# A change to a kernel

A Trainium2 kernel in raw Bass. Each change is traced through the code before it is run; then its result is given, and at the end why.

## The inputs

From the reference program:

~~~python
kernel_name = 'mk_adj_preln_d1_adj_r2_957e18'
_drawn_inputs = setup_inputs
def setup_inputs(seed: int=0):
    np.random.seed(seed)
    _w = jnp.asarray
    def _rec_inputs():
        import jax
        import jax.numpy as jnp
        _gk = jax.random.key(seed)
        x = -0.0002928 + 1 * jax.random.normal(jax.random.fold_in(_gk, 1), (16, 512, 256), jnp.float32)
        _a = jax.random.bernoulli(jax.random.fold_in(_gk, 2), 0.015625, (512, 512))
        _af = _a.astype(jnp.float32)
        adj = _af
        return (x, adj)
    x, adj = _rec_inputs()
    def _L0_gnn_setup():
        import jax, jax.numpy as jnp
        import numpy as np
        B, N, D, H = (4, 1024, 256, 8)
        HD = D // H
        key = jax.random.key(seed)
        ks = jax.random.split(key, 10)
        x = jax.random.normal(ks[0], (B, N, D), dtype=jnp.float32)
        adj = (jax.random.uniform(ks[1], (N, N)) < 0.1).astype(jnp.float32)
        s = 1.0 / np.sqrt(D)
        Wq = jax.random.normal(ks[2], (D, D), dtype=jnp.float32) * s
        Wk = jax.random.normal(ks[3], (D, D), dtype=jnp.float32) * s
        Wv = jax.random.normal(ks[4], (D, D), dtype=jnp.float32) * s
        Wo = jax.random.normal(ks[5], (D, D), dtype=jnp.float32) * s
        bq = jnp.zeros((D,), jnp.float32)
        bk = jnp.zeros((D,), jnp.float32)
        bv = jnp.zeros((D,), jnp.float32)
        bo = jnp.zeros((D,), jnp.float32)
        return {'x': x, 'adj': adj, 'Wq': Wq, 'bq': bq, 'Wk': Wk, 'bk': bk, 'Wv': Wv, 'bv': bv, 'Wo': Wo, 'bo': bo}
    _L0_gnn_all = _L0_gnn_setup()
    _L0_gnn_in = {k: v for k, v in _L0_gnn_all.items() if k in ('Wq', 'bq', 'Wk', 'bk', 'Wv', 'bv', 'Wo', 'bo')}
    del _L0_gnn_all
    return {'x': x, 'adj': adj, 'L0_gnn_Wq': _L0_gnn_in['Wq'], 'L0_gnn_bq': _L0_gnn_in['bq'], 'L0_gnn_Wk': _L0_gnn_in['Wk'], 'L0_gnn_bk': _L0_gnn_in['bk'], 'L0_gnn_Wv': _L0_gnn_in['Wv'], 'L0_gnn_bv': _L0_gnn_in['bv'], 'L0_gnn_Wo': _L0_gnn_in['Wo'], 'L0_gnn_bo': _L0_gnn_in['bo']}
def setup_inputs(seed=0):
    import zlib
    import numpy as np
    out = dict(_drawn_inputs(seed))
    spreads = {'L0_gnn_bq': (0.0, 0.724),
     'L0_gnn_bk': (0.0, 0.8),
     'L0_gnn_bv': (0.0, 0.1),
     'L0_gnn_bo': (0.0, 0.1)}
    factors = {}
    for name, (base, spread) in spreads.items():
        noise = np.random.default_rng([zlib.crc32(name.encode()), seed]).standard_normal(out[name].shape)
        drawn = base * np.exp(spread * noise) if base else spread * noise
        out[name] = jnp.asarray(drawn.astype(out[name].dtype))
    for name, factor in factors.items():
        out[name] = (out[name] * factor).astype(out[name].dtype)
    return out
~~~

## The kernel

This version passes the check below.

~~~python
import math
from contextlib import ExitStack
import concourse.bass as bass
from concourse import mybir
HEADS = 8
EPS = 1e-5
MASKED = 1e9
MASK_UNIT = 625.0
MASK_SCALE = -1600000.0
def gnn_attention(nc, x, adj, Wq, bq, Wk, bk, Wv, bv, Wo, bo, out):
    fp32 = mybir.dt.float32
    fp32r = mybir.dt.float32r
    ALU = mybir.AluOpType
    ACT = mybir.ActivationFunctionType
    B, N, D = x.shape
    P = 128
    HD = D // HEADS
    TT = N // P
    DT = D // P
    G = P // HD
    GROUPS = DT * B
    SCALE = 1.0 / math.sqrt(HD)
    MROW = 3 * HD
    KROWS = MROW + 2 * G
    assert N == 512 and D == 256 and G == 4 and TT == 4 and DT == 2
    SLOTS = 2 * TT
    MAX_AHEAD = 6
    PV_BEHIND = 2
    FIRST_SLOT = -12
    LAST_SLOT = SLOTS * (B + 1)
    JOBS = ("k0", "q1", "k1", "v0", "v1", "o0", "o1", "q0")
    JOB_OF = (1, 1, 1, 1, 1, -1, -1, 2)
    H_AT = 4
    SUMS_BEHIND = 6
    WARM_UP = 40
    STEPS = 6
    x_tiles = x.rearrange("b (t p) d -> b p t d", p=P)
    out_tiles = out.rearrange("b (t p) d -> b p t d", p=P)
    ctx = ExitStack()
    with ctx:
        def sb(name, shape, dt=fp32):
            return ctx.enter_context(nc.sbuf_tensor(name, shape, dt))
        def sem(name):
            return ctx.enter_context(nc.semaphore(name))
        ident = sb("ident", [P, P])
        mask_diag = sb("mask_diag", [P, P], fp32r)
        ones = sb("ones", [P, HD])
        adj_raw = sb("adj_raw", [P, TT, N])
        mask = sb("mask", [P, TT, N])
        maskT = sb("maskT", [P, TT, N], fp32r)
        w_raw = {w: sb(f"w{w}_raw", [P, DT, D]) for w in "qkvo"}
        w_hi = {w: sb(f"w{w}_hi", [P, DT, D], fp32r) for w in "qkv"}
        w_lo = {w: sb(f"w{w}_lo", [P, DT, D], fp32r) for w in "qkv"}
        b_col = {w: sb(f"b{w}_col", [P, DT]) for w in "qkv"}
        bv_wide = sb("bv_wide", [P, DT, P])
        bo_row = sb("bo_row", [P, D])
        c_row = sb("c_row", [P, D])
        pick = sb("pick", [2 * G, G, P])
        x_in = sb("x_in", [P, TT, D])
        stats = sb("stats", [P, TT, 6])
        mean_var = sb("mean_var", [P, TT, 2])
        var_eps = sb("var_eps", [P, TT])
        minus_half = sb("minus_half", [P, TT])
        rs_guess = sb("rs_guess", [P, TT])
        rs_square = sb("rs_square", [P, TT])
        rs_error = sb("rs_error", [P, TT])
        rs_factor = sb("rs_factor", [P, TT])
        rstd = sb("rstd", [P, TT])
        normed = sb("normed", [P, TT, D])
        hT_hi = [sb(f"hT_hi{i}", [P, DT, N], fp32r) for i in range(2)]
        hT_lo = [sb(f"hT_lo{i}", [P, DT, N], fp32r) for i in range(2)]
        parts = [sb(f"parts{g}", [P, 4, N], fp32r) for g in range(DT)]
        part_hi = {f"{w}{g}": parts[g][:, i, :] for g in range(DT) for w, i in (("q", 0), ("k", 3))}
        part_lo = {f"{w}{g}": parts[g][:, i, :] for g in range(DT) for w, i in (("q", 1), ("k", 2))}
        stacks = [sb(f"stacks{g}", [P, 2, G, N], fp32r) for g in range(DT)]
        v_sb = [sb(f"v_sb{i}", [P, TT, D]) for i in range(2)]
        masked_out = [sb(f"masked_out{i}", [P, N]) for i in range(2)]
        row_max = [sb(f"row_max{g}", [P, TT, G]) for g in range(DT)]
        max_cols = [sb(f"max_cols{g}", [P, TT, P // (2 * TT), 2]) for g in range(DT)]
        max_rows = [sb(f"max_rows{g}", [P, P]) for g in range(DT)]
        probsT = [sb(f"probsT{k}", [P, G, N]) for k in range(TT)]
        sums = [sb(f"sums{g}", [P, G, N]) for g in range(DT)]
        log_sum = sb("log_sum", [P, N])
        inv_sum = sb("inv_sum", [P, N])
        attn_raw = sb("attn_raw", [P, N])
        attnT = [[sb(f"attnT{i}{g}", [P, N]) for g in range(DT)] for i in range(2)]
        y = sb("y", [P, TT, D])
        def bank(name):
            return ctx.enter_context(nc.psum_tensor(name, [P, N], fp32))
        ps_max = [bank(f"ps_max{j}") for j in range(G)]
        ps_prob = [bank(f"ps_prob{i}") for i in range(2)]
        ps_attn = bank("ps_attn")
        ps_job = bank("ps_job")
        loaded = {n: sem(f"loaded_{n}") for n in ("Wq", "Wk", "Wv", "Wo", "bqk", "bv", "bo", "adj")}
        ident_ready = sem("ident_ready")
        consts_ready = sem("consts_ready")
        pick_ready = sem("pick_ready")
        pick_stacked = sem("pick_stacked")
        scaled_ready = sem("scaled_ready")
        bias_ready = sem("bias_ready")
        mask_ready = sem("mask_ready")
        diag_ready = sem("diag_ready")
        split_hi_ready = sem("split_hi_ready")
        weights_ready = sem("weights_ready")
        adj_turned = sem("adj_turned")
        maskT_ready = sem("maskT_ready")
        bv_wide_ready = sem("bv_wide_ready")
        c_done = sem("c_done")
        c_ready = sem("c_ready")
        x_loaded = sem("x_loaded")
        x_first = [sem(f"x_first{t}") for t in range(TT)]
        res_loaded = sem("res_loaded")
        stats_ready = sem("stats_ready")
        mean_var_ready = sem("mean_var_ready")
        rs_step = sem("rs_step")
        normed_ready = sem("normed_ready")
        res_ready = sem("res_ready")
        h_done = [sem(f"h_done{d}") for d in range(DT)]
        h_hi_ready = [sem(f"h_hi_ready{d}") for d in range(DT)]
        h_taken = [sem(f"h_taken{d}") for d in range(DT)]
        job_done = {j: sem(f"job_done_{j}") for j in JOBS}
        job_hi = {j: sem(f"job_hi_{j}") for j in JOBS if j[0] in "qk"}
        job_taken = {j: sem(f"job_taken_{j}") for j in JOBS}
        stacked = [[sem(f"stacked{g}_{j}") for j in range(G)] for g in range(DT)]
        max_done = sem("max_done")
        max_taken = sem("max_taken")
        max_hi_ready = sem("max_hi_ready")
        max_lo_ready = sem("max_lo_ready")
        max_turned = sem("max_turned")
        max_rows_ready = sem("max_rows_ready")
        max_stacked = [sem(f"max_stacked{g}") for g in range(DT)]
        seeded = sem("seeded")
        scores_done = sem("scores_done")
        probs_ready = sem("probs_ready")
        added = sem("added")
        attn_done = sem("attn_done")
        sums_done = sem("sums_done")
        attn_taken = sem("attn_taken")
        log_ready = sem("log_ready")
        inv_ready = sem("inv_ready")
        attn_ready = sem("attn_ready")
        stored = sem("stored")
        def wait(eng, s, value):
            if value > 0:
                eng.wait_ge(s, value)
        def has(b):
            return 0 <= b < B
        def has_group(n):
            return 0 <= n < GROUPS
        def job_at(s):
            if s < FIRST_SLOT:
                return None, 0
            b, f = divmod(s, SLOTS)
            j = JOBS[f]
            b += JOB_OF[f]
            return (j, b) if has(b) else (None, 0)
        def job_before(s):
            for at in range(s - 1, FIRST_SLOT - 1, -1):
                j, b = job_at(at)
                if j:
                    return j, b
            return None, 0
        def by_matrix(q):
            return q % 2 == 1 or q == 0
        def seeds(q):
            return sum(not by_matrix(i) for i in range(q + 1))
        def group_summed(s):
            n, k = divmod(s - SUMS_BEHIND, TT)
            return n if k == 0 and has_group(n) else None
        def half_h(s):
            b, d = s // SLOTS + 2, s % SLOTS - H_AT
            return (b, d) if 0 <= d < DT and has(b) else None
        def group_maxima(s):
            n, k = divmod(s + 2, TT)
            return n if k == 0 and has_group(n) else None
        def adds(n, k, j):
            return (n * (TT - 1) + k - 1) * G + j + 1
        block = ctx.enter_context(nc.Block())
        @block.sync
        def _(sp):
            for t in range(TT):
                sp.dma_start(x_in[:, t, :], x_tiles[0][:, t, :]).then_inc(x_first[t], 16)
            def load_weight(w, src):
                sp.dma_start(w_raw[w][:, :, :], src.rearrange("(t p) n -> p t n", p=P)).then_inc(loaded["W" + w], 16)
            load_weight("q", Wq)
            load_weight("k", Wk)
            for w, src in (("q", bq), ("k", bk)):
                sp.dma_start(b_col[w][:, :], src.rearrange("(t p) -> p t", p=P),
                             allow_slow_non_contiguous=True).then_inc(loaded["bqk"], 16)
            sp.dma_start(adj_raw[:, :, :], adj.rearrange("(t p) k -> p t k", p=P)).then_inc(loaded["adj"], 16)
            load_weight("o", Wo)
            sp.dma_start(b_col["v"][:, :], bv.rearrange("(t p) -> p t", p=P),
                         allow_slow_non_contiguous=True).then_inc(loaded["bv"], 16)
            sp.dma_start(bo_row[:, :], bo.partition_broadcast(P)).then_inc(loaded["bo"], 16)
            load_weight("v", Wv)
            sp.wait_ge(pick_ready, 3)
            for g in range(DT):
                for k in range(TT):
                    sp.dma_start(stacks[g][MROW:KROWS, 1, :, k * P:(k + 1) * P].bitcast(fp32),
                                 pick[:, :, :]).then_inc(pick_stacked, 16)
            def load_x(b):
                wait(sp, normed_ready, b * TT)
                sp.dma_start(x_in[:, :, :], x_tiles[b]).then_inc(x_loaded, 16)
            def stack_up(n):
                b, g = divmod(n, DT)
                wait(sp, scores_done, (n - 1) * TT * G)
                wait(sp, job_taken[f"q{g}"], b + 1)
                wait(sp, job_taken[f"k{g}"], b + 1)
                for j in range(G):
                    for r, (a, z, step) in enumerate(((0, 4, 3), (0, 3, 2), (1, 4, 2))):
                        row_tile, head = slice(r * HD, (r + 1) * HD), slice(j * HD, (j + 1) * HD)
                        sp.dma_start(stacks[g][row_tile, :, j, :].bitcast(fp32),
                                     parts[g][head, a:z:step, :].bitcast(fp32)).then_inc(stacked[g][j], 16)
            def stack_maxima(n):
                g = n % DT
                wait(sp, max_rows_ready, n + 1)
                wait(sp, scores_done, (n - 1) * TT * G)
                for t in range(TT):
                    block_t = slice(t * P, (t + 1) * P)
                    rows = max_rows[g][t * P // TT:t * P // TT + 2 * G, :]
                    sp.dma_start(stacks[g][MROW:KROWS, 0, :, block_t].bitcast(fp32),
                                 rows.unsqueeze(1).to_broadcast([2 * G, G, P])).then_inc(max_stacked[g], 16)
            def load_residual(b):
                wait(sp, stored, 32 * b)
                sp.dma_start(y[:, :, :], x_tiles[b]).then_inc(res_loaded, 16)
            def store(b, n):
                wait(sp, job_taken[f"o{n}"], b + 1)
                tiles = slice(2 * n, 2 * n + 2)
                sp.dma_start(out_tiles[b][:, tiles, :], y[:, tiles, :]).then_inc(stored, 16)
            load_x(1)
            for b in range(-1, B + 1):
                if has_group(2 * b + 1):
                    stack_up(2 * b + 1)
                    stack_maxima(2 * b + 1)
                if has(b + 3):
                    load_x(b + 3)
                if has_group(2 * b + 2):
                    stack_up(2 * b + 2)
                if has(b - 1):
                    store(b - 1, 0)
                if has_group(2 * b + 2):
                    stack_maxima(2 * b + 2)
                if has(b - 1):
                    store(b - 1, 1)
                if has(b):
                    load_residual(b)
            sp.wait_ge(stored, 32 * B)
        @block.gpsimd
        def _(pool):
            def inverse_deviation(b):
                done = b * STEPS
                wait(pool, mean_var_ready, (b + 1) * TT)
                pool.tensor_scalar(var_eps[:, :], mean_var[:, :, 1], EPS, None, ALU.add).then_inc(rs_step, 1)
                wait(pool, rs_step, done + 1)
                pool.tensor_tensor(rs_guess[:, :], var_eps[:, :], minus_half[:, :], ALU.pow).then_inc(rs_step, 1)
                wait(pool, rs_step, done + 2)
                pool.tensor_tensor(rs_square[:, :], rs_guess[:, :], rs_guess[:, :], ALU.mult).then_inc(rs_step, 1)
                wait(pool, rs_step, done + 3)
                pool.tensor_tensor(rs_error[:, :], rs_square[:, :], var_eps[:, :], ALU.mult).then_inc(rs_step, 1)
                wait(pool, rs_step, done + 4)
                pool.tensor_scalar(rs_factor[:, :], rs_error[:, :], -0.5, 1.5, ALU.mult, ALU.add).then_inc(rs_step, 1)
                wait(pool, rs_step, done + 5)
                wait(pool, normed_ready, b * TT)
                pool.tensor_tensor(rstd[:, :], rs_guess[:, :], rs_factor[:, :], ALU.mult).then_inc(rs_step, 1)
            pool.memset(ident[:, :], 0.0).then_inc(ident_ready, 1)
            pool.wait_ge(ident_ready, 1)
            pool.affine_select(out=ident[:, :], in_=ident[:, :], compare_op=ALU.not_equal, fill=1.0,
                               base=0, pattern=[[-1, P]], channel_multiplier=1).then_inc(ident_ready, 1)
            pool.memset(minus_half[:, :], -0.5).then_inc(consts_ready, 1)
            pool.wait_ge(consts_ready, 1)
            inverse_deviation(0)
            pool.memset(ones[:, :], 1.0).then_inc(consts_ready, 1)
            for g in range(DT):
                pool.memset(max_cols[g][:, :, :, :], 0.0).then_inc(consts_ready, 1)
            pool.memset(pick[:, :, :], 0.0).then_inc(pick_ready, 1)
            for i in range(2):
                pool.wait_ge(pick_ready, i + 1)
                pool.affine_select(out=pick[:, :, :], in_=pick[:, :, :], compare_op=ALU.not_equal, fill=-1.0,
                                   base=-i, pattern=[[-2, G], [0, P]], channel_multiplier=1).then_inc(pick_ready, 1)
            pool.wait_ge(loaded["bv"], 16)
            pool.tensor_copy(bv_wide[:, :, :],
                             b_col["v"][:, :].unsqueeze(2).to_broadcast([P, DT, P])).then_inc(bv_wide_ready, 1)
            def add(n, k, j):
                g = n % DT
                wait(pool, probs_ready, (n * TT + k) * G + j + 1)
                if k == 1:
                    wait(pool, sums_done, n - 1)
                    first = probsT[0][:, j, :]
                else:
                    wait(pool, added, adds(n, k - 1, j))
                    first = sums[g][:, j, :]
                pool.tensor_tensor(sums[g][:, j, :], first, probsT[k][:, j, :], ALU.add).then_inc(added, 1)
            def residual(b):
                wait(pool, res_loaded, 16 * (b + 1))
                pool.wait_ge(c_ready, 1)
                pool.tensor_tensor(y[:, :, :], y[:, :, :],
                                   c_row[:, :].unsqueeze(1).to_broadcast([P, TT, D]), ALU.add).then_inc(res_ready, 1)
            inverse_deviation(1)
            for n in range(GROUPS):
                b, g = divmod(n, DT)
                if g == 0 and has(b + 2):
                    inverse_deviation(b + 2)
                for k in range(1, TT):
                    for j in range(G):
                        add(n, k, j)
                    if k == 1 and g == 0 and has(b - 1):
                        residual(b - 1)
            residual(B - 1)
        @block.tensor
        def _(pe):
            pe.wait_ge(ident_ready, 2)
            for _ in range(WARM_UP):
                pe.transpose(ps_job[:, :P], ident[:, :], ident[:, :])
            def quad(s):
                n, t = divmod(s + MAX_AHEAD, TT)
                if not has_group(n):
                    return
                b, g = divmod(n, DT)
                wait(pe, job_hi[f"q{g}"], b + 1)
                wait(pe, job_hi[f"k{g}"], b + 1)
                wait(pe, max_taken, (n * TT + t) * G)
                if group_summed(s - 1) is not None:
                    pe.wait_ge(log_ready, group_summed(s - 1) + 1)
                if half_h(s - 1):
                    its, d = half_h(s - 1)
                    pe.wait_ge(h_taken[d], its + 1)
                if group_maxima(s - 1) is not None:
                    pe.wait_ge(max_rows_ready, group_maxima(s - 1) + 1)
                for j in range(G):
                    rows = slice(j * HD, (j + 1) * HD)
                    mm = pe.matmul(ps_max[j][:, :], part_hi[f"q{g}"][rows, t * P:(t + 1) * P],
                                   part_hi[f"k{g}"][rows, :], start=True, stop=True)
                mm.then_inc(max_done, 1)
            def guest(s, j):
                n = (s + MAX_AHEAD) // TT
                if has_group(n):
                    wait(pe, max_taken, (s + MAX_AHEAD) * G + j + 1)
            def attend(s):
                n, k = divmod(s - PV_BEHIND, TT)
                if not has_group(n):
                    return
                b, g = divmod(n, DT)
                wait(pe, probs_ready, (n * TT + k + 1) * G)
                if k == 0:
                    wait(pe, attn_taken, n)
                    wait(pe, job_taken["v0"], b + 1)
                    wait(pe, job_taken["v1"], b + 1)
                for j in range(G):
                    h = g * G + j
                    mm = pe.matmul(ps_attn[j * HD:(j + 1) * HD, :], v_sb[b % 2][:, k, h * HD:(h + 1) * HD],
                                   probsT[k][:, j, :], start=(k == 0), stop=(k == TT - 1))
                mm.then_inc(attn_done, 1)
            def add_up(s):
                n = group_summed(s)
                if n is None:
                    return
                wait(pe, added, adds(n, TT - 1, G - 1))
                guest(s, 0)
                for j in range(G):
                    mm = pe.matmul(ps_max[0][j * HD:(j + 1) * HD, :], ones[:, :], sums[n % DT][:, j, :],
                                   start=True, stop=True)
                mm.then_inc(sums_done, 1)
            def unit(s, j):
                n, k = divmod(s, TT)
                if not has_group(n):
                    return
                b, g = divmod(n, DT)
                q = s * G + j
                dst = ps_prob[q % 2]
                if k == 0:
                    wait(pe, stacked[g][j], (b + 1) * 48)
                    if j == 0:
                        wait(pe, max_stacked[g], (b + 1) * 64)
                if by_matrix(q):
                    wait(pe, probs_ready, q - 1)
                    if q == 0:
                        pe.wait_ge(maskT_ready, TT)
                        pe.wait_ge(pick_stacked, 16 * DT * TT)
                    pe.matmul(dst[:, :], mask_diag[:, :], maskT[:, k, :], start=True, stop=False)
                else:
                    wait(pe, seeded, seeds(q))
                pe.matmul(dst[:, :], stacks[g][:KROWS, 1, j, k * P:(k + 1) * P], stacks[g][:KROWS, 0, j, :],
                          start=False, stop=True, skip_group_check=not by_matrix(q)).then_inc(scores_done, 1)
            def turn_maxima(s):
                n = group_maxima(s)
                if n is None:
                    return
                wait(pe, max_lo_ready, n + 1)
                guest(s, 1)
                pe.transpose(ps_max[1][:, :P], max_cols[n % DT][:, :, :, :].rearrange("p t i c -> p (t i c)"),
                             ident[:, :]).then_inc(max_turned, 1)
            def turn_h(s):
                if not half_h(s):
                    return
                b, d = half_h(s)
                guest(s, 0)
                wait(pe, h_taken[1 - d], b + d)
                wait(pe, normed_ready, (b + 1) * TT)
                for t in range(TT):
                    mm = pe.transpose(ps_max[0][:, t * P:(t + 1) * P], normed[:, t, d * P:(d + 1) * P], ident[:, :])
                mm.then_inc(h_done[d], 1)
            QK_PASSES = ((0, 1), (2, 3), (4,), (5,))
            V_PASSES = ((0, 1, 2, 3), (4, 5, 6, 7), (8, 9), (10, 11))
            def job(s, part):
                j, b = job_at(s)
                if j is None:
                    return
                kind, n = j[0], int(j[1])
                if part == 0:
                    before, its = job_before(s)
                    if before:
                        wait(pe, job_taken[before], its + 1)
                hi, lo = hT_hi[b % 2], hT_lo[b % 2]
                if kind in "qk":
                    cols = slice(n * P, (n + 1) * P)
                    if part == 0:
                        wait(pe, weights_ready, 2)
                        for d in range(DT):
                            wait(pe, h_taken[d], b + 1)
                        if s == -1:
                            pe.wait_ge(c_ready, 1)
                    for i in QK_PASSES[part]:
                        d, term = divmod(i, 3)
                        weight = (w_hi, w_hi, w_lo)[term][kind]
                        moving = (hi, lo, hi)[term]
                        mm = pe.matmul(ps_job[:, :], weight[:, d, cols], moving[:, d, :], start=(i == 0), stop=(i == 5))
                elif kind == "v":
                    if part == 0:
                        wait(pe, weights_ready, 3)
                    for i in V_PASSES[part]:
                        t, rest = divmod(i, 6)
                        d, term = divmod(rest, 3)
                        rows = slice((2 * n + t) * P, (2 * n + t + 1) * P)
                        mm = pe.matmul(ps_job[:, t * D:(t + 1) * D], (hi, hi, lo)[term][:, d, rows],
                                       (w_hi, w_lo, w_hi)[term]["v"][:, d, :], start=(rest == 0), stop=(rest == 5))
                else:
                    if part == 0:
                        wait(pe, attn_ready, 2 * b + 2)
                    t, g = divmod(part, DT)
                    rows = slice((2 * n + t) * P, (2 * n + t + 1) * P)
                    mm = pe.matmul(ps_job[:, t * D:(t + 1) * D], attnT[b % 2][g][:, rows], w_raw["o"][:, g, :],
                                   start=(g == 0), stop=(g == DT - 1))
                if part == 3:
                    mm.then_inc(job_done[j], 1)
            def value_bias():
                pe.wait_ge(job_taken["v1"], 1)
                pe.wait_ge(bv_wide_ready, 1)
                pe.wait_ge(loaded["Wo"], 16)
                for g in range(DT):
                    mm = pe.matmul(ps_job[:, :D], bv_wide[:, g, :], w_raw["o"][:, g, :], start=(g == 0),
                                   stop=(g == DT - 1))
                mm.then_inc(c_done, 1)
            def turn_adj(k):
                if k >= 2:
                    pe.wait_ge(maskT_ready, k - 1)
                if k == 0:
                    pe.wait_ge(loaded["adj"], 16)
                for t in range(TT):
                    mm = pe.transpose(ps_prob[k % 2][:, t * P:(t + 1) * P], adj_raw[:, t, k * P:(k + 1) * P], ident[:, :])
                mm.then_inc(adj_turned, 1)
            for s in range(FIRST_SLOT, LAST_SLOT):
                quad(s)
                attend(s)
                add_up(s)
                unit(s, 0)
                job(s, 0)
                unit(s, 1)
                turn_maxima(s)
                turn_h(s)
                job(s, 1)
                unit(s, 2)
                job(s, 2)
                unit(s, 3)
                job(s, 3)
                if s == -8:
                    turn_adj(0)
                    turn_adj(1)
                if s == -7:
                    turn_adj(2)
                    turn_adj(3)
                if s == -3:
                    value_bias()
        @block.vector
        def _(dve):
            def maximum(s, j):
                n, t = divmod(s + MAX_AHEAD, TT)
                if not has_group(n):
                    return
                wait(dve, max_done, n * TT + t + 1)
                if n == 0 and t == 0 and j == 0:
                    dve.wait_ge(mask_ready, 1)
                wait(dve, max_taken, (n * TT + t) * G + j - 1)
                dve.tensor_tensor_reduce(masked_out[j % 2][:, :], ps_max[j][:, :], mask[:, t, :], 1.0, -3e38, ALU.add, ALU.max,
                                         row_max[n % DT][:, t, j:j + 1]).then_inc(max_taken, 1)
            def split_maxima(s):
                n, t = divmod(s + MAX_AHEAD, TT)
                if t != TT - 1 or not has_group(n):
                    return
                g = n % DT
                wait(dve, consts_ready, 4)
                wait(dve, max_taken, (n + 1) * TT * G)
                wait(dve, max_turned, n - 1)
                dve.tensor_copy(max_cols[g][:, :, :G, 0].bitcast(fp32r), row_max[g][:, :, :]).then_inc(max_hi_ready, 1)
                wait(dve, max_hi_ready, n + 1)
                dve.tensor_tensor(max_cols[g][:, :, :G, 1].bitcast(fp32r), row_max[g][:, :, :],
                                  max_cols[g][:, :, :G, 0], ALU.subtract).then_inc(max_lo_ready, 1)
            def low_part(s):
                j, b = job_at(s - 1)
                if j is None or j[0] not in "qk":
                    return
                kind, g = j[0], int(j[1])
                wait(dve, job_hi[j], b + 1)
                dve.scalar_tensor_tensor(out=part_lo[j], in0=ps_job[:, :], scalar=b_col[kind][:, g:g + 1],
                                         in1=part_hi[j].bitcast(fp32), op0=ALU.add,
                                         op1=ALU.subtract).then_inc(job_taken[j], 1)
            def take_out(s):
                j, b = job_at(s - 1)
                if j is None or j[0] != "o":
                    return
                n = int(j[1])
                wait(dve, job_done[j], b + 1)
                wait(dve, res_ready, b + 1)
                dve.tensor_tensor(y[:, 2 * n:2 * n + 2, :], ps_job[:, :].rearrange("p (t n) -> p t n", n=D),
                                  y[:, 2 * n:2 * n + 2, :], ALU.add).then_inc(job_taken[j], 1)
            def low_h(s):
                if not half_h(s):
                    return
                b, d = half_h(s)
                wait(dve, h_hi_ready[d], b + 1)
                dve.scalar_tensor_tensor(out=hT_lo[b % 2][:, d, :], in0=ps_max[0][:, :], scalar=0.0,
                                         in1=hT_hi[b % 2][:, d, :].bitcast(fp32), op0=ALU.max,
                                         op1=ALU.subtract).then_inc(h_taken[d], 1)
            def take_attention(s):
                n, k = divmod(s - PV_BEHIND, TT)
                if k != TT - 1 or not has_group(n):
                    return
                wait(dve, attn_done, (n + 1) * TT)
                wait(dve, attn_ready, n)
                dve.tensor_copy(attn_raw[:, :], ps_attn[:, :]).then_inc(attn_taken, 1)
            def normalize(s):
                n = group_summed(s)
                if n is None:
                    return
                b, g = divmod(n, DT)
                wait(dve, attn_taken, n + 1)
                wait(dve, inv_ready, n + 1)
                wait(dve, job_done["o1"], b - 1)
                dve.tensor_tensor(attnT[b % 2][g][:, :], attn_raw[:, :], inv_sum[:, :], ALU.mult).then_inc(attn_ready, 1)
            def moments(b, t):
                if b == 0:
                    dve.wait_ge(x_first[t], 16)
                elif t == 0:
                    wait(dve, x_loaded, b * 16)
                dve.bn_stats(stats[:, t, :], x_in[:, t, :]).then_inc(stats_ready, 1)
            def aggregate(b, t):
                wait(dve, stats_ready, b * TT + t + 1)
                dve.bn_aggr(mean_var[:, t, :], stats[:, t, :]).then_inc(mean_var_ready, 1)
            def norm(b, tiles):
                wait(dve, rs_step, (b + 1) * STEPS)
                for d in range(DT):
                    wait(dve, h_done[d], b)
                for t in tiles:
                    dve.tensor_scalar(normed[:, t, :], x_in[:, t, :], mean_var[:, t, 0:1], rstd[:, t:t + 1],
                                      ALU.subtract, ALU.mult).then_inc(normed_ready, 1)
            def layer_norm(s):
                b, f = s // SLOTS + 2, s % SLOTS
                if not has(b) or b == 0:
                    return
                if f == 0:
                    for t in range(TT):
                        moments(b, t)
                        if t > 0:
                            aggregate(b, t - 1)
                    aggregate(b, TT - 1)
                elif f == 2:
                    norm(b, (0, 1))
                elif f == 3:
                    norm(b, (2, 3))
            def weight_low(w, n):
                dve.wait_ge(split_hi_ready, n)
                dve.tensor_tensor(w_lo[w][:, :, :], w_raw[w][:, :, :], w_hi[w][:, :, :].bitcast(fp32),
                                  ALU.subtract).then_inc(weights_ready, 1)
            for t in range(TT):
                moments(0, t)
                if t > 0:
                    aggregate(0, t - 1)
            aggregate(0, TT - 1)
            norm(0, range(TT))
            dve.wait_ge(loaded["Wq"], 16)
            dve.tensor_scalar(w_raw["q"][:, :, :], w_raw["q"][:, :, :], SCALE, None,
                              ALU.mult).then_inc(scaled_ready, 1)
            weight_low("k", 1)
            weight_low("q", 2)
            dve.wait_ge(loaded["bqk"], 32)
            dve.tensor_scalar(b_col["q"][:, :], b_col["q"][:, :], SCALE, None, ALU.mult).then_inc(bias_ready, 1)
            for s in range(FIRST_SLOT, LAST_SLOT):
                maximum(s, 0)
                maximum(s, 1)
                if s == -8:
                    dve.wait_ge(bias_ready, 1)
                low_part(s)
                take_out(s)
                take_attention(s)
                maximum(s, 2)
                maximum(s, 3)
                low_h(s)
                split_maxima(s)
                layer_norm(s)
                normalize(s)
                if s == -9:
                    dve.wait_ge(loaded["adj"], 16)
                    dve.tensor_scalar(mask[:, :, :], adj_raw[:, :, :], 1.0, MASKED,
                                      ALU.subtract, ALU.mult).then_inc(mask_ready, 1)
                if s == -5:
                    weight_low("v", 3)
                if s == -3:
                    dve.wait_ge(c_done, 1)
                    dve.wait_ge(loaded["bo"], 16)
                    dve.tensor_tensor(c_row[:, :], ps_job[:, :D], bo_row[:, :], ALU.add).then_inc(c_ready, 1)
        @block.scalar
        def _(act):
            def weight_high(w):
                act.wait_ge(loaded["W" + w], 16)
                act.activation(w_hi[w][:, :, :], w_raw[w][:, :, :], ACT.Copy).then_inc(split_hi_ready, 1)
            weight_high("k")
            act.wait_ge(scaled_ready, 1)
            weight_high("q")
            act.wait_ge(bias_ready, 1)
            act.wait_ge(ident_ready, 2)
            act.activation(mask_diag[:, :], ident[:, :], ACT.Copy, scale=MASK_SCALE).then_inc(diag_ready, 1)
            def exponential(s, j):
                n, k = divmod(s, TT)
                if not has_group(n):
                    return
                q = s * G + j
                wait(act, scores_done, q + 1)
                if j == 0:
                    wait(act, attn_done, (n - 1) * TT + k + 1)
                if n > 0:
                    wait(act, added, adds(n - 1, max(k, 1), j))
                act.activation(probsT[k][:, j, :], ps_prob[q % 2][:, :], ACT.Exp).then_inc(probs_ready, 1)
            def seed(s, j):
                q = s * G + j
                if not 0 <= q < GROUPS * TT * G or by_matrix(q):
                    return
                k = q // G % TT
                if q < 4:
                    act.wait_ge(maskT_ready, TT)
                wait(act, probs_ready, q - 1)
                act.activation(ps_prob[q % 2][:, :], maskT[:, k, :].bitcast(fp32), ACT.Copy,
                               scale=MASK_SCALE).then_inc(seeded, 1)
            def high_part(s):
                j, b = job_at(s - 1)
                if j is None or j[0] not in "qk":
                    return
                kind, g = j[0], int(j[1])
                wait(act, job_done[j], b + 1)
                for head in range(G):
                    wait(act, stacked[g][head], b * 48)
                wait(act, max_done, (2 * b + g - 1) * TT)
                act.activation(part_hi[j], ps_job[:, :], ACT.Identity,
                               bias=b_col[kind][:, g:g + 1]).then_inc(job_hi[j], 1)
            def take_v(s):
                j, b = job_at(s - 1)
                if j is None or j[0] != "v":
                    return
                n = int(j[1])
                wait(act, job_done[j], b + 1)
                wait(act, attn_done, (b - 1) * DT * TT)
                act.activation(v_sb[b % 2][:, 2 * n:2 * n + 2, :], ps_job[:, :].rearrange("p (t n) -> p t n", n=D),
                               ACT.Copy).then_inc(job_taken[j], 1)
            def high_h(s):
                if not half_h(s):
                    return
                b, d = half_h(s)
                wait(act, h_done[d], b + 1)
                wait(act, job_done["v1"], b - 1)
                act.activation(hT_hi[b % 2][:, d, :], ps_max[0][:, :], ACT.Relu).then_inc(h_hi_ready[d], 1)
            def take_maxima(s):
                n = group_maxima(s)
                if n is None:
                    return
                wait(act, max_turned, n + 1)
                wait(act, max_stacked[n % DT], n // DT * 64)
                act.activation(max_rows[n % DT][:, :], ps_max[1][:, :P], ACT.Copy).then_inc(max_rows_ready, 1)
            def invert(s):
                n = group_summed(s)
                if n is None:
                    return
                wait(act, sums_done, n + 1)
                act.activation(log_sum[:, :], ps_max[0][:, :], ACT.Ln).then_inc(log_ready, 1)
            def invert_end(s):
                n = group_summed(s)
                if n is None:
                    return
                act.wait_ge(log_ready, n + 1)
                wait(act, attn_ready, n)
                act.activation(inv_sum[:, :], log_sum[:, :], ACT.Exp, scale=-1.0).then_inc(inv_ready, 1)
            for s in range(FIRST_SLOT, LAST_SLOT):
                high_part(s)
                take_v(s)
                exponential(s, 0)
                seed(s, 2)
                exponential(s, 1)
                invert(s)
                take_maxima(s)
                high_h(s)
                exponential(s, 2)
                seed(s + 1, 0)
                invert_end(s)
                exponential(s, 3)
                if s in (-8, -7):
                    for k in ((0, 1) if s == -8 else (2, 3)):
                        act.wait_ge(adj_turned, k + 1)
                        act.activation(maskT[:, k, :], ps_prob[k % 2][:, :], ACT.Copy, bias=MASK_UNIT,
                                       scale=-MASK_UNIT).then_inc(maskT_ready, 1)
                if s == -6:
                    weight_high("v")
_INS = ['x', 'adj', 'L0_gnn_Wq', 'L0_gnn_bq', 'L0_gnn_Wk', 'L0_gnn_bk', 'L0_gnn_Wv', 'L0_gnn_bv', 'L0_gnn_Wo',
        'L0_gnn_bo']
def kernel(**inputs):
    import numpy as _np
    import concourse.bacc as _bacc
    from concourse import mybir as _mybir
    from concourse.bass_utils import run_bass_kernel_spmd as _run
    nc = _bacc.Bacc("TRN2", target_bir_lowering=False, num_devices=1)
    arrays, args = {}, []
    for name in _INS:
        a = _np.ascontiguousarray(inputs[name])
        arrays[f"in_{name}_dram"] = a
        args.append(nc.dram_tensor(f"in_{name}_dram", a.shape, _mybir.dt.from_np(a.dtype), kind="ExternalInput").ap())
    args.append(nc.dram_tensor("out_0_dram", arrays["in_x_dram"].shape, _mybir.dt.float32, kind="ExternalOutput").ap())
    gnn_attention(nc, *args)
    r = _run(nc, [arrays], core_ids=[0])
    return r.results[0]["out_0_dram"]
~~~

## The check

Each version is built for the chip and then run in the instruction-level simulator with its race detector on. The run must end, and the outputs must be finite and agree with the reference within bounds. A version can fail by a data race, a semaphore race, a deadlock, NaN or inf, wrong values, a read of memory that it has not written, or a refusal by the build. The simulator fills memory that was never written with NaN and refuses most reads of bytes that still belong to an earlier tile. The race detector takes semaphore waits and drains, with what follows from them, as order. Queue order serves between TensorE's matmuls and transposes, except in the row-tile case below; on another engine it does not order a compute instruction's write after an earlier compute instruction's read, whatever the distance. It also counts as data races, when nothing orders them, two engines on one PSUM bank and 32-partition quadrant, reads included; two matmuls from different row tiles of one tiling mode into one bank and quadrant; and two Pool instructions in which different Q7 cores both read or both write the same 16 partitions, the cores being counted from each operand's start partition. A wait on an engine's compute instruction covers its earlier compute instructions. Most reads of SBUF or PSUM bytes last written under another tensor's name are refused, padding included.

## Change 1, to the kernel above

~~~diff
--- before.py
+++ after.py
@@ -31,9 +31,9 @@
     JOBS = ("k0", "q1", "k1", "v0", "v1", "o0", "o1", "q0")
     JOB_OF = (1, 1, 1, 1, 1, -1, -1, 2)
     H_AT = 4
-    SUMS_BEHIND = 6
+    SUMS_BEHIND = 5
     WARM_UP = 40
-    STEPS = 6
+    STEPS = 8
     x_tiles = x.rearrange("b (t p) d -> b p t d", p=P)
     out_tiles = out.rearrange("b (t p) d -> b p t d", p=P)
     ctx = ExitStack()
@@ -66,6 +66,8 @@
         rs_error = sb("rs_error", [P, TT])
         rs_factor = sb("rs_factor", [P, TT])
         rstd = sb("rstd", [P, TT])
+        mean_rstd = sb("mean_rstd", [P, TT])
+        shift = sb("shift", [P, TT])
         normed = sb("normed", [P, TT, D])
         hT_hi = [sb(f"hT_hi{i}", [P, DT, N], fp32r) for i in range(2)]
         hT_lo = [sb(f"hT_lo{i}", [P, DT, N], fp32r) for i in range(2)]
@@ -80,9 +82,9 @@
         max_rows = [sb(f"max_rows{g}", [P, P]) for g in range(DT)]
         probsT = [sb(f"probsT{k}", [P, G, N]) for k in range(TT)]
         sums = [sb(f"sums{g}", [P, G, N]) for g in range(DT)]
-        log_sum = sb("log_sum", [P, N])
-        inv_sum = sb("inv_sum", [P, N])
-        attn_raw = sb("attn_raw", [P, N])
+        sum_cols = sb("sum_cols", [P, N // HD, HD])
+        inv_cols = sb("inv_cols", [P, N // HD])
+        inv_sum = sb("inv_sum", [P, N // HD, HD])
         attnT = [[sb(f"attnT{i}{g}", [P, N]) for g in range(DT)] for i in range(2)]
         y = sb("y", [P, TT, D])
         def bank(name):
@@ -135,8 +137,8 @@
         added = sem("added")
         attn_done = sem("attn_done")
         sums_done = sem("sums_done")
-        attn_taken = sem("attn_taken")
-        log_ready = sem("log_ready")
+        sums_turned = sem("sums_turned")
+        inv_cols_ready = sem("inv_cols_ready")
         inv_ready = sem("inv_ready")
         attn_ready = sem("attn_ready")
         stored = sem("stored")
@@ -262,6 +264,10 @@
                 wait(pool, rs_step, done + 5)
                 wait(pool, normed_ready, b * TT)
                 pool.tensor_tensor(rstd[:, :], rs_guess[:, :], rs_factor[:, :], ALU.mult).then_inc(rs_step, 1)
+                wait(pool, rs_step, done + 6)
+                pool.tensor_tensor(mean_rstd[:, :], mean_var[:, :, 0], rstd[:, :], ALU.mult).then_inc(rs_step, 1)
+                wait(pool, rs_step, done + 7)
+                pool.tensor_scalar(shift[:, :], mean_rstd[:, :], -1.0, None, ALU.mult).then_inc(rs_step, 1)
             pool.memset(ident[:, :], 0.0).then_inc(ident_ready, 1)
             pool.wait_ge(ident_ready, 1)
             pool.affine_select(out=ident[:, :], in_=ident[:, :], compare_op=ALU.not_equal, fill=1.0,
@@ -320,7 +326,7 @@
                 wait(pe, job_hi[f"k{g}"], b + 1)
                 wait(pe, max_taken, (n * TT + t) * G)
                 if group_summed(s - 1) is not None:
-                    pe.wait_ge(log_ready, group_summed(s - 1) + 1)
+                    pe.wait_ge(sums_turned, group_summed(s - 1) + 1)
                 if half_h(s - 1):
                     its, d = half_h(s - 1)
                     pe.wait_ge(h_taken[d], its + 1)
@@ -342,7 +348,7 @@
                 b, g = divmod(n, DT)
                 wait(pe, probs_ready, (n * TT + k + 1) * G)
                 if k == 0:
-                    wait(pe, attn_taken, n)
+                    wait(pe, attn_ready, n)
                     wait(pe, job_taken["v0"], b + 1)
                     wait(pe, job_taken["v1"], b + 1)
                 for j in range(G):
@@ -530,38 +536,40 @@
                 dve.scalar_tensor_tensor(out=hT_lo[b % 2][:, d, :], in0=ps_max[0][:, :], scalar=0.0,
                                          in1=hT_hi[b % 2][:, d, :].bitcast(fp32), op0=ALU.max,
                                          op1=ALU.subtract).then_inc(h_taken[d], 1)
-            def take_attention(s):
-                n, k = divmod(s - PV_BEHIND, TT)
-                if k != TT - 1 or not has_group(n):
-                    return
-                wait(dve, attn_done, (n + 1) * TT)
+            def invert(s):
+                n = group_summed(s)
+                if n is None:
+                    return
+                wait(dve, sums_done, n + 1)
+                wait(dve, inv_cols_ready, n)
+                dve.transpose(sum_cols[:, :, :].rearrange("p c i -> p (c i)"), ps_max[0][:, :]).then_inc(sums_turned, 1)
+                dve.wait_ge(sums_turned, n + 1)
+                wait(dve, inv_ready, n)
+                dve.reciprocal(inv_cols[:, :], sum_cols[:, :, 0]).then_inc(inv_cols_ready, 1)
+                dve.wait_ge(inv_cols_ready, n + 1)
                 wait(dve, attn_ready, n)
-                dve.tensor_copy(attn_raw[:, :], ps_attn[:, :]).then_inc(attn_taken, 1)
+                dve.transpose(inv_sum[:, :, :],
+                              inv_cols[:, :].unsqueeze(2).to_broadcast([P, N // HD, HD])).then_inc(inv_ready, 1)
             def normalize(s):
                 n = group_summed(s)
                 if n is None:
                     return
                 b, g = divmod(n, DT)
-                wait(dve, attn_taken, n + 1)
                 wait(dve, inv_ready, n + 1)
+                wait(dve, attn_done, (n + 1) * TT)
                 wait(dve, job_done["o1"], b - 1)
-                dve.tensor_tensor(attnT[b % 2][g][:, :], attn_raw[:, :], inv_sum[:, :], ALU.mult).then_inc(attn_ready, 1)
+                dve.tensor_tensor(attnT[b % 2][g][:, :], ps_attn[:, :],
+                                  inv_sum[:, :, :].rearrange("p c i -> p (c i)"), ALU.mult).then_inc(attn_ready, 1)
             def moments(b, t):
                 if b == 0:
                     dve.wait_ge(x_first[t], 16)
                 elif t == 0:
                     wait(dve, x_loaded, b * 16)
+                    wait(dve, rs_step, b * STEPS)
                 dve.bn_stats(stats[:, t, :], x_in[:, t, :]).then_inc(stats_ready, 1)
             def aggregate(b, t):
                 wait(dve, stats_ready, b * TT + t + 1)
                 dve.bn_aggr(mean_var[:, t, :], stats[:, t, :]).then_inc(mean_var_ready, 1)
-            def norm(b, tiles):
-                wait(dve, rs_step, (b + 1) * STEPS)
-                for d in range(DT):
-                    wait(dve, h_done[d], b)
-                for t in tiles:
-                    dve.tensor_scalar(normed[:, t, :], x_in[:, t, :], mean_var[:, t, 0:1], rstd[:, t:t + 1],
-                                      ALU.subtract, ALU.mult).then_inc(normed_ready, 1)
             def layer_norm(s):
                 b, f = s // SLOTS + 2, s % SLOTS
                 if not has(b) or b == 0:
@@ -572,10 +580,6 @@
                         if t > 0:
                             aggregate(b, t - 1)
                     aggregate(b, TT - 1)
-                elif f == 2:
-                    norm(b, (0, 1))
-                elif f == 3:
-                    norm(b, (2, 3))
             def weight_low(w, n):
                 dve.wait_ge(split_hi_ready, n)
                 dve.tensor_tensor(w_lo[w][:, :, :], w_raw[w][:, :, :], w_hi[w][:, :, :].bitcast(fp32),
@@ -585,7 +589,6 @@
                 if t > 0:
                     aggregate(0, t - 1)
             aggregate(0, TT - 1)
-            norm(0, range(TT))
             dve.wait_ge(loaded["Wq"], 16)
             dve.tensor_scalar(w_raw["q"][:, :, :], w_raw["q"][:, :, :], SCALE, None,
                               ALU.mult).then_inc(scaled_ready, 1)
@@ -600,13 +603,13 @@
                     dve.wait_ge(bias_ready, 1)
                 low_part(s)
                 take_out(s)
-                take_attention(s)
+                invert(s)
                 maximum(s, 2)
                 maximum(s, 3)
+                normalize(s)
                 low_h(s)
                 split_maxima(s)
                 layer_norm(s)
-                normalize(s)
                 if s == -9:
                     dve.wait_ge(loaded["adj"], 16)
                     dve.tensor_scalar(mask[:, :, :], adj_raw[:, :, :], 1.0, MASKED,
@@ -622,12 +625,6 @@
             def weight_high(w):
                 act.wait_ge(loaded["W" + w], 16)
                 act.activation(w_hi[w][:, :, :], w_raw[w][:, :, :], ACT.Copy).then_inc(split_hi_ready, 1)
-            weight_high("k")
-            act.wait_ge(scaled_ready, 1)
-            weight_high("q")
-            act.wait_ge(bias_ready, 1)
-            act.wait_ge(ident_ready, 2)
-            act.activation(mask_diag[:, :], ident[:, :], ACT.Copy, scale=MASK_SCALE).then_inc(diag_ready, 1)
             def exponential(s, j):
                 n, k = divmod(s, TT)
                 if not has_group(n):
@@ -683,31 +680,35 @@
                 wait(act, max_turned, n + 1)
                 wait(act, max_stacked[n % DT], n // DT * 64)
                 act.activation(max_rows[n % DT][:, :], ps_max[1][:, :P], ACT.Copy).then_inc(max_rows_ready, 1)
-            def invert(s):
-                n = group_summed(s)
-                if n is None:
-                    return
-                wait(act, sums_done, n + 1)
-                act.activation(log_sum[:, :], ps_max[0][:, :], ACT.Ln).then_inc(log_ready, 1)
-            def invert_end(s):
-                n = group_summed(s)
-                if n is None:
-                    return
-                act.wait_ge(log_ready, n + 1)
-                wait(act, attn_ready, n)
-                act.activation(inv_sum[:, :], log_sum[:, :], ACT.Exp, scale=-1.0).then_inc(inv_ready, 1)
+            def norm(b, tiles):
+                wait(act, rs_step, (b + 1) * STEPS)
+                for d in range(DT):
+                    wait(act, h_done[d], b)
+                for t in tiles:
+                    act.activation(normed[:, t, :], x_in[:, t, :], ACT.Identity, bias=shift[:, t:t + 1],
+                                   scale=rstd[:, t:t + 1]).then_inc(normed_ready, 1)
+            def layer_norm(s):
+                b, f = s // SLOTS + 2, s % SLOTS
+                if has(b) and b > 0 and f in (2, 3):
+                    norm(b, (2 * f - 4, 2 * f - 3))
+            weight_high("k")
+            norm(0, range(TT))
+            act.wait_ge(scaled_ready, 1)
+            weight_high("q")
+            act.wait_ge(bias_ready, 1)
+            act.wait_ge(ident_ready, 2)
+            act.activation(mask_diag[:, :], ident[:, :], ACT.Copy, scale=MASK_SCALE).then_inc(diag_ready, 1)
             for s in range(FIRST_SLOT, LAST_SLOT):
                 high_part(s)
                 take_v(s)
                 exponential(s, 0)
                 seed(s, 2)
                 exponential(s, 1)
-                invert(s)
                 take_maxima(s)
                 high_h(s)
                 exponential(s, 2)
                 seed(s + 1, 0)
-                invert_end(s)
+                layer_norm(s)
                 exponential(s, 3)
                 if s in (-8, -7):
                     for k in ((0, 1) if s == -8 else (2, 3)):
~~~

### Trace

1. The diff, hunk by hunk.
 - `SUMS_BEHIND` goes from 6 to 5, and `STEPS` from 6 to 8.
 - New SBUF tensors `mean_rstd` and `shift`, each [128, 4].
 - `log_sum`, the old `inv_sum` and `attn_raw` go. `sum_cols` [128, 16, 32], `inv_cols` [128, 16] and `inv_sum` [128, 16, 32] come.
 - Semaphores `attn_taken` and `log_ready` go; `sums_turned` and `inv_cols_ready` come.
 - Pool gains two instructions, making `mean_rstd` and `shift`.
 - PE `quad` waits on `sums_turned`; `attend` waits on `attn_ready`.
 - DVE loses `take_attention` and `norm`. It gains `invert` (transpose, reciprocal, transpose), and `normalize` reads `ps_attn` directly.
 - `moments` gains a `rs_step` wait.
 - In the DVE loop, `invert` stands before `maximum(s, 2)` and `normalize` before `low_h`.
 - ACT loses `invert` and `invert_end`, gains `norm` and `layer_norm`, and its start-up block moves down.

2. `STEPS` and the Pool chain. Per batch the increments are var_eps, guess, square, error, factor, rstd, mean_rstd and shift: 8, equal to `STEPS`. The waits `done + 1` to `done + 7` cover each predecessor. `rstd` waits for `normed_ready >= b * TT`, so the ACT reads of old `rstd` and `shift` are over before either is overwritten. `norm(b)` waits for `(b + 1) * 8`, so `shift` is complete before its first read. This closes.

3. Is `mean_var` overwritten while Pool still reads it in the new multiply? The added `wait(dve, rs_step, b * STEPS)` at t = 0 of `moments` waits for 8 at b = 1 and 120 at b = 15. That is all steps of the previous batch, and it comes before any `aggregate(b, ...)`. Closed.

4. `x_in` is now read by ACT `norm` and by DVE `bn_stats`. `load_x(1)` waits for `normed_ready >= 4`. ACT's norm waited on `rs_step`, which followed `mean_var_ready`, so the `bn_stats` reads are covered too. `normed` is overwritten after `wait(act, h_done[d], b)`. The ACT operands are [P, 1] scale and bias with Identity, a form the Trainium skill's ScalarE page describes as per-partition pointers.

5. Start-up deadlock? ACT does `weight_high("k")`, then norm(0), which needs 8 Pool steps. Those need only DVE's statistics and `minus_half`. DVE then does `scaled_ready` after `Wq`, `weight_low("k", 1)` and `weight_low("q", 2)`; ACT supplies split 1 before norm and split 2 after `scaled_ready`. SP's `load_x(1)` waits for norm(0), which does not depend on it. In the loop, ACT's norm(2) at slots 2 and 3 needs `inverse_deviation(2)`, which Pool issues before the adds of group 0. No cycle.

6. The DVE inverse. In `ps_max[0]` the 32 rows of head j all hold sum(q). The 32x32 block transpose puts sum(32c + r) in row r of block c, so `sum_cols[:, :, 0]` is that sum. The reciprocal gives [128, 16]. Broadcasting over 32 and transposing gives rows that all hold 1/sum(32c + r) at column 32c + r, the layout `normalize` wants. The outputs are SBUF fp32, and both chained reads have waits: `sums_turned >= n + 1` and `inv_cols_ready >= n + 1`. `normalize` takes one PSUM input and one SBUF input, within the PSUM rule. Closed.

7. `ps_attn`. For group n the last `attend` is at slot 4n + 5, before `add_up` in the same slot. `normalize(4n + 5)` waits for `attn_done >= 4(n + 1)`. The next group's first `attend`, at slot 4n + 6, waits for `attn_ready >= n + 1`. Group 0: slot 5, values 4 and 1. Last group 31: slot 129, `attn_done` 128, below `LAST_SLOT` 136. Ordered, no cycle.

8. The new slots of `add_up`. `group_summed(s)` holds at s = 4n + 5: 5, 9, 13, 17, ... Modulo 8 these are 5 and 1. With the old value they were 6 and 2. Who else uses `ps_max[0]`? `half_h(s)` holds for s % 8 in {4, 5}. Do the two now meet? At s = 5: `group_summed(5)` = 0, and `half_h(5)` = (2, 1), with has(2) true. Both hold in one slot. The same happens at 13, 21 and so on while batch s // 8 + 2 is below 16.

9. Slot 5 on PE, in order:
 - `quad(5)` writes all four `ps_max` banks.
 - `add_up(5)` waits on `added`, then `guest(5, 0)`: `max_taken >= 45`. It writes `ps_max[0]` with the sums and raises `sums_done` to 1.
 - `unit(5, 0)` and `unit(5, 1)` follow; `job(5, 0)` is None, since o0 would have batch -1. `turn_maxima(5)` returns, as 7 % 4 is not 0.
 - `turn_h(5)` does `guest(5, 0)` again (45, already met), `wait(pe, h_taken[0], 3)`, `wait(pe, normed_ready, 12)`, then transposes into `ps_max[0][:, t * P:(t + 1) * P]`.

 On DVE, `invert(5)` waits for `sums_done >= 1` and reads all of `ps_max[0]`, raising `sums_turned`. The only PE wait on `sums_turned` is in `quad(6)`, after `turn_h(5)`.

10. Does another wait order DVE's read before PE's transposes?
 - `h_taken[0] >= 3` comes from `low_h(4)`, issued before `invert(5)`.
 - `max_taken >= 45` comes from `maximum(5, 0)`, also before it.
 - `normed_ready >= 12` comes from ACT at slots 2 and 3.
 - `unit(5, 0)`, q = 20, waits on `seeded`; that seed is issued in ACT's slot 4 behind `probs_ready` 19.
 - `unit(5, 1)`, q = 21, waits for `probs_ready >= 20`, from `exponential(4, 3)`. That rests on scores, `added` and `attn_done`, none of which comes from `invert(5)`.

 No path exists. PE may overwrite the sums while DVE reads them, or before. The Trainium skill's PSUM page says TensorE and VectorE on one bank and quadrant at once raise a collision with no arbitration, so the pair is a bank conflict as well as a write against an unordered read.

11. Could the slot-5 transposes be held up by something later? `job(13, 0)` in slot 13 waits for `attn_ready >= 2`, from `normalize(9)`; that is also earlier than `invert(13)`. Later collisions are therefore equally open. Slots with s % 8 = 1 have no `turn_h`, and `quad(s + 1)` with `sums_turned` closes them wherever `quad(s + 1)` does not return early.

12. Weighing. The start-up, the Pool chain, the transposes and `ps_attn` all hold. The one fault is the shared bank `ps_max[0]` in slot 5, first met with group 0 and batch 2. It is unordered on every schedule. Overwritten sums would also give wrong values, but the race is the first-met form. The forecast is a data race between DVE's `invert(5)` read and PE's `turn_h(5)` write.

Verdict before the run: it fails with a data race (chance of passing: 3 in 100).

### Result

The version failed with a data race.

~~~text
PsumBankConflict: PSUM bank conflict (core 0): DVE READ(ps_max0) and the earlier PE WRITE(ps_max0) both use PSUM bank 0, partitions 0-31, and nothing orders them: the earlier instruction is PE instruction #282 and engine DVE is only synchronized with PE instructions through #275.
Prior Instruction I-2783 :  PE Matmult out=[dt.float32@ps_max0_set+384:[[512, 128], [1, 128]]] in=[dt.float32@ident_set:[[128, 128], [1, 128]], dt.float32@normed_set+896:[[1024, 128], [1, 128]]] start_tensor_calc=True stop_tensor_calc=True is_transpose=True tile_size=(128, 128) tile_position=(0, 0)  update:S[h_done1]++1
Current Instruction I-7604 : DVE StreamTranspose wait:S[sums_done]>=1 out=[dt.float32@sum_cols_set:[[512, 128], [1, 512]]] in=[dt.float32@ps_max0_set:[[512, 128], [1, 512]]]  update:S[sums_turned]++1
~~~

## Trying a fix

Steps 9 and 10 found it. The DVE StreamTranspose is `invert(5)`, synchronized through PE #275, the last `add_up(5)` matmul. Three unit matmuls and four transposes follow; #282 is the fourth, at `ps_max0_set+384`. `turn_h` needs a `sums_turned` wait; `quad(s + 1)` comes too late.

~~~diff
--- before.py
+++ after.py
@@ -401,4 +401,6 @@
                 b, d = half_h(s)
                 guest(s, 0)
+                if group_summed(s) is not None:
+                    pe.wait_ge(sums_turned, group_summed(s) + 1)
                 wait(pe, h_taken[1 - d], b + d)
                 wait(pe, normed_ready, (b + 1) * TT)
~~~

At slots 5, 13 and onward the transposes into `ps_max[0]` now follow DVE's read of the sums. `invert(s)` needs only `add_up(s)` and DVE work fed by earlier PE instructions, so no cycle appears. `high_h` follows through `h_done`. In the tail, where `quad` returns early, `attn_ready` in `attend` protects the bank. The remaining risk is a hidden fault in the broadcast transpose or the moved normalisation; the recount of their waits found none. Chance of passing: 86 in 100.

The patched version passed the check.

The run confirms that the wait suffices for this check; the patched version was not run on a chip. It cures the fault: it stands only where `add_up` and `turn_h` share a slot, and holds the transposes, with the PE work queued behind them, until DVE has read the sums. It could equally stand before `turn_h(s)` in the slot loop. "`invert(s)` needs only" is too narrow: DVE's earlier work also waits for ACT, Pool and SP.

## Why change 1 failed

The deciding rule is on the Trainium skill's PSUM page: two engines must be kept apart on one bank and quadrant. Before the change the sums fell at s % 8 of 6 or 2: at 6, `quad(s)` first waited for `h_taken`, and 2 has no `turn_h`. On a chip too, overlapping accesses could collide without arbitration and return wrong data, or the sums be overwritten.

The trace in hindsight. Step 8 decided it by finding that `group_summed(5)` and `half_h(5)` hold together; steps 9 and 10 ruled out every wait in between, and that reading held. The trace named no second fault. The pass of the patched version settles for the simulator the start-up order, the 8-step Pool chain, the two block transposes and the direct reads of `ps_attn`; for a chip these are not run.

To carry over. When a constant shifts one user of a borrowed PSUM bank to another slot, list every other user of that bank by slot residue, and check that the wait releasing the bank comes before the next user in the same slot and not only at the start of the following one.
